# A change to a kernel

A Trainium2 kernel in raw Bass. Each change is traced through the code before it is run; then its result is given, and at the end why.

## The inputs

The reference program's inputs, by name, type and shape:

~~~text
x: float32 [1024, 512]
src: int32 [17408]
dst: int32 [17408]
L0_gnn_weight: float32 [512, 512]
L0_gnn_bias: float32 [512]
L0_ffn_gate_w: float32 [512, 16]
L0_ffn_gate_b: float32 [16]
L0_ffn_w1: float32 [16, 512, 1024]
L0_ffn_b1: float32 [16, 1024]
L0_ffn_w2: float32 [16, 1024, 512]
L0_ffn_b2: float32 [16, 512]
L0_ffn_gamma: float32 [16, 512]
L0_ffn_beta: float32 [16, 512]
L1_gnn_gate_W: float32 [512, 4]
L1_gnn_gate_b: float32 [4]
L1_gnn_Wl: float32 [4, 2, 512, 512]
L1_gnn_bl: float32 [4, 2, 512]
L1_gnn_Wr: float32 [4, 2, 512, 512]
L1_ffn_controller: float32 [512, 16, 4]
L1_ffn_f1: float32 [512, 16, 4, 32]
L1_ffn_f2: float32 [16, 4, 32, 512]
~~~

## The kernel

This version passes the check below. Parts that the changes do not touch are left out, as marked.

~~~python
from contextlib import ExitStack
import concourse.bass as bass
import concourse.mybir as mybir
P = 128
ALU = mybir.AluOpType
ACT = mybir.ActivationFunctionType
AX = mybir.AxisListType
F32 = mybir.dt.float32
F16 = mybir.dt.float16
FR = mybir.dt.float32r
I32 = mybir.dt.int32
N, D = 1024, 512
TT, DC = N // P, D // P
LN_EPS = 1e-5
class Chain:
    def __init__(self, sem):
        self.eng, self.sem, self.n = None, sem, 0
    def on(self, eng):
        self.eng = eng
        return self
    def __call__(self, ins):
        self.n += 1
        ins.then_inc(self.sem, 1)
        self.eng.wait_ge(self.sem, self.n)
class Kit:
    def __init__(self, nc, ctx):
        self.nc = nc
        self.semaphores = set()
        self.dve_chain = Chain(self.sem(ctx, "dve_own"))
        self.pool_chain = Chain(self.sem(ctx, "pool_own"))
    def sb(self, ctx, name, shape, dt=F32):
        return ctx.enter_context(self.nc.sbuf_tensor(name, shape, dt))
    def ps(self, ctx, name, shape, dt=F32):
        return ctx.enter_context(self.nc.psum_tensor(name, shape, dt))
    def sem(self, ctx, name):
        handle = ctx.enter_context(self.nc.semaphore(name))
        assert handle.num not in self.semaphores
        self.semaphores.add(handle.num)
        return handle
def rsqrt_steps(dve, step, out, var, eps, half, tmp):
    step(dve.tensor_scalar(half, var, eps, None, ALU.add))
    dve.tensor_scalar(tmp.bitcast(I32), half.bitcast(I32), 1, None, ALU.logical_shift_right)
    step(dve.tensor_scalar(half, half, -0.5, None, ALU.mult))
    step(dve.tensor_scalar(out.bitcast(I32), tmp.bitcast(I32), -1.0, float(0x5F3759DF), ALU.mult, ALU.add))
    for _ in range(3):
        if len(out.shape) == 2 and out.shape[1] == 1:
            step(dve.tensor_scalar(tmp, out, out, half, ALU.mult, ALU.mult))
        else:
            step(dve.tensor_tensor(tmp, out, out, ALU.mult))
            step(dve.tensor_tensor(tmp, tmp, half, ALU.mult))
        step(dve.scalar_tensor_tensor(out, tmp, 1.5, out, ALU.add, ALU.mult))
def row_stats(dve, st, t):
    return dve.bn_stats(st.stats[:, t, :], st.x[:, t, :])
def norm_stats(dve, step, st):
    for t in range(TT):
        ins = dve.bn_aggr(st.mv[:, t, :], st.stats[:, t, :])
    step(ins)
    step(dve.tensor_copy(st.var[:, :], st.mv[:, :, 1]))
    rsqrt_steps(dve, step, st.rstd[:, :], st.var[:, :], LN_EPS, st.half[:, :], st.tmp[:, :])
def norm_tile(dve, st, xn, t):
    return dve.tensor_scalar(xn[:, t, :], st.x[:, t, :], st.mv[:, t, 0:1], st.rstd[:, t:t + 1],
                             ALU.subtract, ALU.mult)
def product(pe, ps, left, right, n, start, stop, **kw):
    terms = [(a, b, i) for i in range(n) for a, b in ((0, 0), (0, 1), (1, 0))]
    for u, (a, b, i) in enumerate(terms):
        ins = pe.matmul(ps, left(a, i), right(b, i), start=start and u == 0, stop=stop and u == len(terms) - 1, **kw)
    return ins
E = 17408
EC = E // P
G = 5
ECP = EC + 2 * G
WD = 64
NW = N // WD
WN = WD * TT
CODE = 8
LB = 8
VISITS = 2 * G
GROUPS = -(-EC // G)
EXTRA = (GROUPS - 2) * NW
COUNT_MAX = 4095
class Persistent:
    def __init__(self, kit, ctx, graph_ctx):
# ... lines 83 to 95 left out
        self.rest_dram = kit.nc.dram_tensor("rest_dram", (P, TT, N), F32, kind="Internal").ap()
def turn_tile(pe, ps, st, t, xn_ready, xnT_ready, xnT_turned):
    pe.wait_ge(xn_ready, t + 1)
    if t >= 2:
        pe.wait_ge(xnT_ready, t - 1)
    for c in range(DC):
        ins = pe.transpose(ps[:, t % 2, c * P:(c + 1) * P], st.xn[:, t, c * P:(c + 1) * P], st.ident[:, :])
    ins.then_inc(xnT_turned, 1)
def take_tile(act, ps, st, t, xnT_ready, xnT_turned):
    act.wait_ge(xnT_turned, t + 1)
    act.activation(st.xnT[:, :, t * P:(t + 1) * P], ps[:, t % 2, :].rearrange("p (c m) -> p c m", m=P), ACT.Copy
                   ).then_inc(xnT_ready, 1)
def stage_graph(kit, st, x, src, dst, weight, bias):
    nc = kit.nc
    with ExitStack() as ctx:
# ... lines 111 to 182 left out
        with nc.Block() as block:
# ... lines 184 to 220 left out
            def _(dve):
# ... lines 222 to 294 left out
                with dve.Fori(0, extras) as i:
                    chunk = dve.value_load(extra_c[0:1, bass.ds(i, 1)], min_val=0, max_val=EC)
                    w = dve.value_load(extra_w[0:1, bass.ds(i, 1)], min_val=0, max_val=NW - 1)
                    for k in range(G):
                        dve.wait_ge(slots_free, i * G + (k + 1))
                        dve.tensor_scalar(hot_code[:, k, :], iota_16[:, :], ends[:, 1, bass.ds(chunk + k, 1)],
                                          shift[:, bass.ds(w, 1)], ALU.subtract, ALU.is_equal).then_inc(slots_full, 1)
                    dve.wait_ge(slots_free, i * G + 2 * G)
                    dve.tensor_tensor(exact[:, :, bass.ds(w * WD, WD)], exact[:, :, bass.ds(w * WD, WD)],
                                      ps_c[:, 0, :].rearrange("p (d h) -> p h d", h=TT), ALU.add
                                      ).then_inc(extra_taken, 1)
                def take_window(w):
                    dve.wait_ge(slots_free, extras * G + (w * VISITS + VISITS + G))
                    dve.tensor_tensor(exact[:, :, w * WD:(w + 1) * WD], exact[:, :, w * WD:(w + 1) * WD],
                                      ps_c[:, w % 2, :].rearrange("p (d h) -> p h d", h=TT), ALU.add
                                      ).then_inc(window_taken, 1)
                for w in range(NW):
# ... lines 312 to 314 left out
                    for i in range(VISITS):
                        dve.wait_ge(slots_free, extras * G + (w * VISITS + i + 1))
                        dve.tensor_scalar(hot_code[:, i % G, :], iota_16[:, :], ends[:, 1, bass.ds(first + i, 1)],
                                          float(-WN * w), ALU.subtract, ALU.is_equal).then_inc(slots_full, 1)
                    if w >= 1:
                        take_window(w - 1)
# ... lines 321 to 330 left out
                rsqrt_steps(dve, step, dinv[:, :], deg[:, :], 1.0, st.half[:, :], st.tmp[:, :])
                dve.nop().then_inc(dinv_ready, 1)
                dve.wait_ge(h_ready, TT)
                for t in range(TT):
# ... lines 335 to 356 left out
                with dve.If(dve.value_load(st.many[0:1, 0:1], min_val=0, max_val=1)):
                    for i in range(2 * TT):
# ... lines 359 to 362 left out
                        dve.tensor_tensor(rest[:, i % 2, :], exact[:, s, half], st.countT[:, s, half].bitcast(F32),
                                          ALU.subtract).then_inc(rest_ready, 1)
            @block.tensor
            def _(pe):
# ... lines 367 to 381 left out
                def weigh(m, c):
                    pe.wait_ge(xnT_ready, m + 1)
                    ins = pe.matmul(ps_m[:, m % 4, :], st.xnT[:, c, m * P:(m + 1) * P], wgt[:, c, :],
                                    start=c == 0, stop=c == DC - 1)
                    if c == DC - 1:
                        ins.then_inc(h_done, 1)
                def turn_count(t):
                    for half in range(2):
                        if t >= 1:
                            pe.wait_ge(turned_taken, t)
                        else:
                            pe.wait_ge(xnT_ready, TT)
                        for j in range(4):
                            ins = pe.transpose(ps_t[:, half, j * P:(j + 1) * P],
                                               exact[:, 4 * half + j, t * P:(t + 1) * P], st.ident[:, :])
                        ins.then_inc(turned, 1)
                pe.nop().then_inc(slots_free, G)
                pe.wait_ge(w_in, 32)
                pe.wait_ge(consts, 2)
                pe.wait_ge(table_ready, 1)
                def low_hot(chunk, i):
                    return hot_lo[:, bass.ds(chunk + i, 1), :].rearrange("p o m -> p (o m)")
                extras = pe.value_load(most[0:1, 0:1], min_val=1, max_val=EXTRA)
                low = pe.value_load(most[0:1, 1:2], min_val=1, max_val=EC // LB)
                pe.nop().then_inc(extra_taken, 1)
                with pe.Fori(0, extras) as i:
                    chunk = pe.value_load(extra_c[0:1, bass.ds(i, 1)], min_val=0, max_val=EC)
# ... lines 409 to 458 left out
                def low_hots(k):
                    for i in range(LB):
                        c = k * LB + i
                        ins = act.activation(away[:, k % 2, i, :], iota_16[:, 0:P], ACT.Abs, bias=ends[:, 0, c:c + 1])
                    ins.then_inc(away_ready, 1)
                    act.wait_ge(away_ready, k + 1)
                    act.activation(hot_lo[:, k * LB:(k + 1) * LB, :], away[:, k % 2, :, :], ACT.Relu,
                                   bias=1.0, scale=-1.0).then_inc(lo_ready, 1)
# ... lines 467 to 473 left out
                def take_h(m):
                    act.wait_ge(h_done, m + 1)
                    act.activation(h[:, m, :], ps_m[:, m % 4, :], ACT.Copy).then_inc(h_ready, 1)
                def take_sign(t):
                    for half in range(2):
                        act.wait_ge(turned, 2 * t + half + 1)
                        ins = act.activation(sign[:, t, half * 512:(half + 1) * 512], ps_t[:, half, :], ACT.Sign)
                    ins.then_inc(sign_ready, 1)
                    for half in range(2):
                        ins = act.activation(ps_t[:, half, :], ps_t[:, half, :], ACT.Copy,
                                             accum_out=deg_half[:, half, t:t + 1])
                    ins.then_inc(turned_taken, 1)
# ... lines 486 to 501 left out
EX, F, TOPK = 16, 1024, 2
FC = F // P
MAXT = N * TOPK // P + EX - 1
LISTS = 32
STEPS = 11
W2Q = 4
class LoopChain:
    def __init__(self, eng, sem, start):
        self.eng, self.sem, self.start, self.n = eng, sem, start, 0
    def __call__(self, ins):
        self.n += 1
        ins.then_inc(self.sem, 1)
        self.eng.wait_ge(self.sem, self.start + self.n)
def stage_moe(kit, st, gate_w, gate_b, w1, b1, w2, b2, gamma, beta):
    nc = kit.nc
    xn_dram = nc.dram_tensor("xn_dram", (N, D), F32, kind="Internal").ap()
    y_dram = nc.dram_tensor("y_dram", ((MAXT + 2) * P, D), F32, kind="Internal").ap()
    with ExitStack() as outer:
# ... lines 520 to 534 left out
        def load_w1(sp, e, b):
            sp.dma_start(w1_sb[:, b, :, :], w1[bass.ds(e, 1)].rearrange("e (c p) f -> p (e c) f", p=P)
                         ).then_inc(w1_in[b], 16)
            for i, v in enumerate((b2, gamma, beta)):
                sp.dma_start(affine[:, b, i, :], v[bass.ds(e, 1)].rearrange("e d -> (e d)").partition_broadcast(P)
                             ).then_inc(affine_in[b], 16)
        def load_w2(sp, e):
            sp.dma_start(w2_sb[:, :, :], w2[bass.ds(e, 1)].rearrange("e (f p) d -> p (e f) d", p=P)
                         ).then_inc(w2_in, 16)
        with ExitStack() as ctx:
# ... lines 545 to 555 left out
            before = sb("before", [P, P])
# ... lines 557 to 591 left out
            with nc.Block() as block:
# ... lines 593 to 608 left out
                def _(pool):
                    step = kit.pool_chain.on(pool)
                    pool.iota(iota_i[:, :], pattern=[[1, P]], base=0, channel_multiplier=0)
                    pool.iota(node_i[:, :], pattern=[[P, TT]], base=0, channel_multiplier=1)
                    step(pool.memset(before[:, :], 1.0))
                    pool.affine_select(out=before[:, :], in_=before[:, :], compare_op=ALU.is_ge, fill=0.0,
                                       base=-1, pattern=[[1, P]], channel_multiplier=-1).then_inc(consts, 1)
                    pool.wait_ge(xn_stored, 16)
                    pool.wait_ge(listed_ready, 1)
                    pool.indirect_dma_start(out=rows[:, :], out_offset=None, in_=xn_dram,
                                            in_offset=bass.IndirectOffsetOnAxis(ap=rowlist[:, 0:1], axis=0)
                                            ).then_inc(rows_in, 16)
                @block.vector
                def _(dve):
                    step = kit.dve_chain.on(dve)
                    norm_stats(dve, step, st)
                    for t in range(TT):
# ... lines 626 to 637 left out
                    for t in range(TT):
                        dve.max_index(which[:, t, :], best[:, t, :], score[:, t, :])
                    dve.tensor_tensor(gap[:, :], best[:, :, 1], best[:, :, 0], ALU.subtract).then_inc(gap_ready, 1)
                    dve.wait_ge(gap_ready, 1)
                    step(dve.tensor_copy(which_f[:, :, :], which[:, :, 0:TOPK]))
# ... lines 643 to 665 left out
                    step(dve.tensor_tensor_scan(upto[:, :], st.ones[:, 0:EX], tiles[:, :], 0.0, ALU.mult, ALU.add))
                    step(dve.tensor_tensor(start[:, :], upto[:, :], tiles[:, :], ALU.subtract))
                    dve.tensor_copy(table[0:1, 0, :], tiles[0:1, :])
                    dve.tensor_copy(table[0:1, 1, :], start[0:1, :])
# ... lines 670 to 724 left out
                def _(act):
                    for t in range(TT):
                        take_tile(act, ps_t, st, t, xnT_ready, xnT_turned)
                    for q in range(2):
                        act.wait_ge(scored_T, q + 1)
                        act.activation(scoreT[:, q * 512:(q + 1) * 512], ps_q[:, q, :], ACT.Copy
                                       ).then_inc(scoreT_ready, 1)
                    act.wait_ge(gap_ready, 1)
                    act.activation(ratio[:, :], gap[:, :], ACT.Exp).then_inc(ratio_ready, 1)
        with ExitStack() as ctx:
# ... lines 735 to 741 left out
            y = sb("y", [P, D])
            y_norm = sb("y_norm", [P, D])
            y_out = sb("y_out", [P, D])
            zeros = sb("zeros", [P, D])
            stat = sb("stat", [P, 6])
            mean = sb("mean", [P, 2])
            rs = sb("rs", [P, 3])
            ps_x = kit.ps(ctx, "ps_x", [P, DC, P])
            ps_h = kit.ps(ctx, "ps_h", [P, FC, P])
# ... lines 751 to 755 left out
            y_done, y_taken = sem("y_done"), sem("y_taken")
            y_normed, y_scaled = sem("y_normed"), sem("y_scaled")
            y_ready, y_stored = sem("y_ready"), sem("y_stored")
            own = sem("own3")
            zeros_ready, zeros_stored = sem("zeros_ready"), sem("zeros_stored")
            def expert(eng, pair, b, of_first=None):
                e = pair * 2 + b
                if of_first is None:
                    before = eng.value_load(table[0:1, 1, bass.ds(e, 1)], min_val=0, max_val=MAXT - 1)
                else:
                    before = (of_first[2] + of_first[1]).with_bounds(min_val=0, max_val=MAXT - 1)
                tiles = eng.value_load(table[0:1, 0, bass.ds(e, 1)], min_val=1, max_val=TT)
                return e, tiles, before
            with nc.Block() as block:
                @block.sync
                def _(sp):
                    sp.wait_ge(w2_ready, W2Q)
                    load_w2(sp, 1)
                    with sp.Fori(0, EX // 2 - 1) as pair:
                        this = None
                        for b in range(2):
                            this = e, tiles, before = expert(sp, pair, b, this)
                            sp.wait_ge(w2_ready, (e + 2) * W2Q)
                            load_w2(sp, e + 2)
                            sp.wait_ge(y_ready, before + tiles + 1)
                            load_w1(sp, e + 2, b)
                    _, n, before = expert(sp, EX // 2 - 1, 1)
                    sp.wait_ge(zeros_ready, 1)
                    with sp.Fori(0, before * -1 - n + (MAXT + 1)) as i:
                        tile = (before + n + 1 + i).with_bounds(min_val=0, max_val=MAXT + 1)
                        sp.dma_start(y_dram[bass.ds(tile * P, P), :], zeros[:, :]).then_inc(zeros_stored, 16)
                        sp.wait_ge(zeros_stored, (i + 1) * 16)
                @block.gpsimd
                def _(pool):
                    def gather():
                        pool.indirect_dma_start(out=rows[:, :], out_offset=None, in_=xn_dram,
                                                in_offset=bass.IndirectOffsetOnAxis(ap=index[:, :], axis=0)
                                                ).then_inc(rows_in, 16)
                    def gather_and_scale(g, pair, b):
                        pool.wait_ge(rows_turned, g + 2)
                        following = (g + 2).with_bounds(min_val=0, max_val=LISTS + 1)
                        pool.tensor_copy(index[:, :], rowlist[:, bass.ds(following, 1)]).then_inc(index_ready, 1)
                        pool.wait_ge(index_ready, 1)
                        pool.wait_ge(index_ready, g + 2)
                        gather()
                        pool.wait_ge(affine_in[b], (pair + 1) * 48)
                        pool.wait_ge(y_normed, g + 1)
                        pool.wait_ge(y_stored, (g + 1) * 16)
                        pool.tensor_tensor(y_out[:, :], y_norm[:, :], affine[:, b, 1, :], ALU.mult
                                           ).then_inc(y_scaled, 1)
                        pool.wait_ge(y_scaled, g + 1)
                        pool.tensor_tensor(y_out[:, :], y_out[:, :], affine[:, b, 2, :], ALU.add
                                           ).then_inc(y_ready, 1)
                        pool.wait_ge(y_ready, g + 2)
                    pool.wait_ge(rows_turned, 1)
                    pool.tensor_copy(index[:, :], rowlist[:, 1:2]).then_inc(index_ready, 1)
                    pool.wait_ge(index_ready, 1)
                    gather()
                    pool.memset(y_out[:, :], 0.0).then_inc(y_ready, 1)
                    with pool.Fori(0, EX // 2) as pair:
                        this = None
                        for b in range(2):
                            this = _, tiles, before = expert(pool, pair, b, this)
                            with pool.Fori(0, tiles) as j:
                                gather_and_scale(before + j, pair, b)
                    last = pool.value_load(table[0:1, 1, EX - 1:EX], min_val=0, max_val=MAXT - 1)
                    n = pool.value_load(table[0:1, 0, EX - 1:EX], min_val=1, max_val=TT)
                    pool.wait_ge(rows_in, (last + n + 2) * 16)
                    pool.tensor_tensor(y_norm[:, 0:1], affine[:, 1, 1, 0:1], affine[:, 1, 1, 0:1], ALU.mult)
                @block.tensor
                def _(pe):
                    def turn(g):
                        pe.wait_ge(rows_in, (g + 1) * 16)
                        for c in range(DC):
                            ins = pe.transpose(ps_x[:, c, :], rows[:, c * P:(c + 1) * P], st.ident[:, :])
                        ins.then_inc(rows_turned, 1)
                    turn(0)
                    with pe.Fori(0, EX // 2) as pair:
                        this = None
                        for b in range(2):
                            this = _, tiles, before = expert(pe, pair, b, this)
                            with pe.Fori(0, tiles) as j:
                                g = before + j
                                pe.wait_ge(w1_in[b], (pair + 1) * 16)
                                pe.wait_ge(rowsT_ready, g + 1)
                                for f in range(FC):
                                    if f % 4 == 0:
                                        pe.wait_ge(h_taken, (g + 1) * 2 + (f // 4 - 1))
                                    for c in range(DC):
                                        ins = pe.matmul(ps_h[:, f, :], w1_sb[:, b, c, f * P:(f + 1) * P],
# ... lines 846 to 858 left out
                def _(act):
                    def take_rows(g):
                        act.wait_ge(rows_turned, g + 1)
                        act.activation(rowsT[:, :, :], ps_x[:, :, :], ACT.Copy).then_inc(rowsT_ready, 1)
                    def store(g):
                        act.wait_ge(y_ready, g + 1)
                        act.dma_start(y_dram[bass.ds(g * P, P), :], y_out[:, :]).then_inc(y_stored, 16)
                    def split_w2(number, b):
                        act.wait_ge(w2_in, number * 16)
                        for i in range(W2Q):
                            part = slice(i * FC // W2Q, (i + 1) * FC // W2Q)
                            act.activation(w2_hl[:, b, 0, part, :], w2_sb[:, part, :], ACT.Copy).then_inc(w2_high, 1)
                    act.nop().then_inc(h_taken, 2)
                    take_rows(0)
                    split_w2(1, 0)
                    with act.Fori(0, EX // 2) as pair:
                        this = None
                        for b in range(2):
                            this = e, tiles, before = expert(act, pair, b, this)
                            with act.Fori(0, tiles) as j:
                                g = (before + j).with_bounds(min_val=0, max_val=MAXT - 1)
                                for f in range(FC):
                                    if f % 4 == 0:
                                        act.wait_ge(h_done, g * 2 + (f // 4 + 1))
                                        act.wait_ge(y_done, g + 1)
                                    ins = act.activation(hT[:, f, :], ps_h[:, f, :], ACT.Gelu,
                                                         bias=b1T[:, bass.ds(e * FC + f, 1)])
                                    if f % 4 == 3:
                                        ins.then_inc(h_taken, 1)
                                        act.wait_ge(h_taken, g * 2 + (f // 4 + 3))
                                        act.activation(hT_hl[:, 0, f - 3:f + 1, :], hT[:, f - 3:f + 1, :], ACT.Copy
                                                       ).then_inc(h_high, 1)
                                take_rows(g + 1)
                                store(g)
                                with act.If(act.value_load(first[0:1, bass.ds(g, 1)], min_val=0, max_val=1)):
                                    split_w2(e + 2, 1 - b)
                    _, n, last = expert(act, EX // 2 - 1, 1)
                    store((last + n).with_bounds(min_val=1, max_val=MAXT))
                    act.wait_ge(y_stored, (last + n + 1) * 16)
                    act.activation(hT[:, 0, 0:1], hT[:, 0, 0:1], ACT.Copy)
                @block.vector
                def _(dve):
                    dve.memset(zeros[:, :], 0.0).then_inc(zeros_ready, 1)
                    def split_w2(number, b):
                        for i in range(W2Q):
                            part = slice(i * FC // W2Q, (i + 1) * FC // W2Q)
                            dve.wait_ge(w2_high, number * W2Q + (i + 1 - W2Q))
                            dve.tensor_tensor(w2_hl[:, b, 1, part, :], w2_sb[:, part, :],
                                              w2_hl[:, b, 0, part, :].bitcast(F32), ALU.subtract).then_inc(w2_ready, 1)
                    split_w2(1, 0)
                    dve.nop().then_inc(y_taken, 1)
                    dve.nop().then_inc(y_done, 1)
                    with dve.Fori(0, EX // 2) as pair:
                        this = None
                        for b in range(2):
                            this = e, tiles, before = expert(dve, pair, b, this)
                            with dve.Fori(0, tiles) as j:
                                g = (before + j).with_bounds(min_val=0, max_val=MAXT - 1)
                                for i in range(2):
                                    dve.wait_ge(h_high, g * 2 + (i + 1))
                                    half = slice(i * 4, i * 4 + 4)
                                    dve.tensor_tensor(hT_hl[:, 1, half, :], hT[:, half, :],
                                                      hT_hl[:, 0, half, :].bitcast(F32), ALU.subtract
                                                      ).then_inc(hT_ready, 1)
                                with dve.If(dve.value_load(first[0:1, bass.ds(g, 1)], min_val=0, max_val=1)):
                                    split_w2(e + 2, 1 - b)
                                step = LoopChain(dve, own, g * STEPS)
                                dve.wait_ge(affine_in[b], (pair + 1) * 48)
                                dve.wait_ge(y_done, g + 2)
                                ins = dve.tensor_tensor(y[:, :], ps_y[:, :], affine[:, b, 0, :], ALU.add)
                                ins.then_inc(y_taken, 1)
                                dve.wait_ge(y_taken, g + 2)
                                step(dve.bn_stats(stat[:, :], y[:, :]))
                                dve.memset(rs[:, 0:1], 0.0)
                                step(dve.bn_aggr(mean[:, :], stat[:, :]))
                                rsqrt_steps(dve, step, rs[:, 0:1], mean[:, 1:2], LN_EPS, rs[:, 1:2], rs[:, 2:3])
                                dve.wait_ge(y_ready, g + 1)
                                dve.tensor_scalar(y_norm[:, :], y[:, :], mean[:, 0:1], rs[:, 0:1],
                                                  ALU.subtract, ALU.mult).then_inc(y_normed, 1)
                                dve.wait_ge(y_normed, g + 1)
                                assert step.n == STEPS
        with ExitStack() as ctx:
            sem = lambda n: kit.sem(ctx, n)
            taken = kit.sb(ctx, "taken", [P, TOPK, TT, D])
            rows_in = [sem(f"rows_in4_{i}") for i in range(TT // 2)]
            with nc.Block() as block:
                @block.gpsimd
                def _(pool):
                    for t in range(TT):
                        for k in range(TOPK):
                            pool.indirect_dma_start(out=taken[:, k, t, :], out_offset=None, in_=y_dram,
                                                    in_offset=bass.IndirectOffsetOnAxis(
                                                        ap=place[:, k, t:t + 1], axis=0)).then_inc(rows_in[t // 2], 16)
                @block.vector
                def _(dve):
                    step = kit.dve_chain.on(dve)
                    for t in range(TT):
                        dve.wait_ge(rows_in[t // 2], 64)
                        for k in range(TOPK):
                            step(dve.scalar_tensor_tensor(st.x[:, t, :], taken[:, k, t, :], weight[:, t, k:k + 1],
                                                          st.x[:, t, :], ALU.mult, ALU.add))
                        row_stats(dve, st, t)
GX, LAYERS = 4, 2
HQ = 4
def sum_rows(pe, ps, st, rows, t, many, rest, rest_in, rest_used, number, ready=None):
    for s in range(TT):
        if ready is not None:
            pe.wait_ge(ready, s + 1)
        if s == TT - 1:
            with pe.If(many):
                pe.wait_ge(rest_in, number * 16)
                for r in range(TT):
                    for part in range(2):
                        ins = pe.matmul(ps, rest[:, r, :], rows[:, part, r, :], start=False, stop=False,
                                        skip_group_check=True)
                ins.then_inc(rest_used, 1)
        for part in range(2):
            ins = pe.matmul(ps, st.countT[:, s, t * P:(t + 1) * P], rows[:, part, s, :],
                            start=s == 0 and part == 0, stop=s == TT - 1 and part == 1, skip_group_check=True)
    return ins
def load_rest(pool, st, rest, rest_in, rest_used, tiles, steps):
    many = pool.value_load(st.many[0:1, 0:1], min_val=0, max_val=1)
    with pool.If(many):
        with pool.Fori(0, steps) as step:
            with pool.Fori(0, tiles) as t:
                pool.wait_ge(rest_used, step * tiles + t + 1)
                pool.dma_start(rest[:, :, :].bitcast(F32), st.rest_dram[:, :, bass.ds(t * P, P)]).then_inc(rest_in, 16)
                pool.wait_ge(rest_in, (step * tiles + t + 1) * 16)
def stage_sage(kit, st, gate_w, gate_b, wl, bl, wr):
    nc = kit.nc
    hT_dram = nc.dram_tensor("hT_dram", (GX, 2, D, N), F32, kind="Internal").ap()
# ... lines 990 to 1003 left out
        def load_first(sp, e, b):
            for i, m in enumerate((wl, wr)):
                sp.dma_start(w[:, b, i, :, :], m[bass.ds(e, 1), 0, :, :].rearrange("e (c p) n -> p (e c) n", p=P)
                             ).then_inc(w1_in[b], 16)
        def load_h(sp, hT, e, q):
            for a in range(2):
                sp.dma_start(hT(q)[:, a, :, :].bitcast(F32),
                             hT_dram[bass.ds(e, 1), a, :, q * N // HQ:(q + 1) * N // HQ]
                             .rearrange("e (c p) n -> p (e c) n", p=P)).then_inc(h_in[q], 16)
# ... lines 1013 to 1019 left out
def load_second(sp, w, w_in, wl, wr, e):
    for i, m in enumerate((wl, wr)):
        sp.dma_start(w[:, i, :, :], m[bass.ds(e, 1), 1, :, :].rearrange("e (c p) n -> p (e c) n", p=P)
                     ).then_inc(w_in, 16)
def sage_inputs(kit, st, gate_w, gate_b, bl, prob, inv, bias, rest, xnT, meanT, xn, load_first, w1_in):
    nc = kit.nc
    with ExitStack() as ctx:
        sb = lambda *a: kit.sb(ctx, *a)
        sem = lambda n: kit.sem(ctx, n)
        xn_hl = sb("xn_hl", [P, 2, TT, D], FR)
        mean = sb("mean5", [P, 2, D])
        gw = sb("gw5", [P, DC, GX])
        gw_hl = sb("gw_hl5", [P, 2, DC, GX], FR)
# ... lines 1033 to 1046 left out
        TURNS = [("xn", 0)] + [u for t in range(1, TT) for u in (("xn", t), ("mean", t - 1))] + [("mean", TT - 1)]
        with nc.Block() as block:
            @block.sync
            def _(sp):
                sp.dma_start(gw[:, :, :], gate_w.rearrange("(c p) e -> p c e", p=P)).then_inc(loaded, 16)
                sp.dma_start(gb[:, :], gate_b.partition_broadcast(P)).then_inc(loaded, 16)
                sp.dma_start(bias_rows[:, :], bl.rearrange("e l (c p) -> (e l c) p", p=P)).then_inc(loaded, 16)
                for b in range(2):
                    load_first(sp, b, b)
                for b in range(2):
                    sp.wait_ge(w1_in[b], 32)
            @block.gpsimd
            def _(pool):
                load_rest(pool, st, rest, rest_in, rest_used, TT, 1)
            @block.vector
            def _(dve):
                step = kit.dve_chain.on(dve)
                norm_stats(dve, step, st)
                for t in range(TT):
                    norm_tile(dve, st, xn, t).then_inc(xn_ready, 1)
                for t in range(TT):
                    dve.wait_ge(high_ready, t + 1)
                    dve.tensor_tensor(xn_hl[:, 1, t, :], xn[:, t, :], xn_hl[:, 0, t, :].bitcast(F32), ALU.subtract
                                      ).then_inc(low_ready, 1)
                dve.wait_ge(gw_high, 1)
                dve.tensor_tensor(gw_hl[:, 1, :, :], gw[:, :, :], gw_hl[:, 0, :, :].bitcast(F32), ALU.subtract
                                  ).then_inc(gw_ready, 1)
                step(dve.tensor_scalar(inv[:, :], st.deg_in[:, :], 1.0, None, ALU.max))
                step(dve.reciprocal(inv[:, :], inv[:, :]))
                step(dve.scalar_tensor_tensor(inv[:, :], st.deg_in[:, :], 0.0, inv[:, :], ALU.is_gt, ALU.mult))
                for t in range(TT + 1):
                    if t < TT:
                        dve.wait_ge(sum_done, t + 1)
                        if t >= 2:
                            dve.wait_ge(turned, TURNS.index(("mean", t - 2)) + 1)
                        dve.tensor_scalar(mean[:, t % 2, :], ps_a[:, t % 2, :], inv[:, t:t + 1], None, ALU.mult
                                          ).then_inc(mean_ready, 1)
                    for what, tile in ((("xn", t),) if t < TT else ()) + ((("mean", t - 1),) if t >= 1 else ()):
                        i, out = TURNS.index((what, tile)), {"xn": xnT, "mean": meanT}[what]
                        dve.wait_ge(turned_high, i + 1)
                        dve.tensor_tensor(out[:, 1, :, tile * P:(tile + 1) * P], ps_t[:, i % 2, :, :],
                                          out[:, 0, :, tile * P:(tile + 1) * P].bitcast(F32), ALU.subtract
                                          ).then_inc(turned_low, 1)
                dve.wait_ge(bias_turned, 1)
# ... lines 1091 to 1096 left out
            def _(pe):
                def turn(what, t):
                    i = TURNS.index((what, t))
                    if i >= 2:
                        pe.wait_ge(turned_low, i - 1)
                    for c in range(DC):
                        rows = xn[:, t, c * P:(c + 1) * P] if what == "xn" else mean[:, t % 2, c * P:(c + 1) * P]
                        ins = pe.transpose(ps_t[:, i % 2, c, :], rows, st.ident[:, :])
                    ins.then_inc(turned, 1)
# ... lines 1106 to 1108 left out
                pe.transpose(ps_b[:, :], bias_rows[:, :], st.ident[0:n, 0:n]).then_inc(bias_turned, 1)
                pe.nop().then_inc(rest_used, 1)
                for t in range(TT + 1):
                    if t < TT:
# ... lines 1113 to 1117 left out
                    if t >= 1:
# ... lines 1119 to 1125 left out
                        pe.wait_ge(mean_ready, t)
                        turn("mean", t - 1)
            @block.scalar
            def _(act):
                for t in range(TT):
                    act.wait_ge(xn_ready, t + 1)
                    act.activation(xn_hl[:, 0, t, :], xn[:, t, :], ACT.Copy).then_inc(high_ready, 1)
                    if t == TT - 1:
                        act.wait_ge(loaded, 48)
                        act.activation(gw_hl[:, 0, :, :], gw[:, :, :], ACT.Copy).then_inc(gw_high, 1)
                for i, (what, t) in enumerate(TURNS):
                    out = {"xn": xnT, "mean": meanT}[what]
                    act.wait_ge(turned, i + 1)
                    act.activation(out[:, 0, :, t * P:(t + 1) * P], ps_t[:, i % 2, :, :], ACT.Copy
                                   ).then_inc(turned_high, 1)
def sage_first_layers(kit, st, wl, wr, prob, gate, bias, xnT, meanT, w, load, w_in, w2_in, hT_dram,
                      hT_first, load_h, stored):
    nc = kit.nc
    PAIRS = GX // 2
    UNITS = [(b, j) for b in range(2) for j in range(DC)]
    def over_pairs(eng, body):
        with eng.Fori(0, PAIRS - 1) as pair:
            body(pair, False)
        body(PAIRS - 1, True)
    with ExitStack() as ctx:
# ... lines 1151 to 1168 left out
        with nc.Block() as block:
            @block.sync
            def _(sp):
                def store(pair, b, j):
                    u = (pair * 2 + b) * DC + j
                    sp.wait_ge(low, u * 2 + 4)
                    sp.dma_start(hT_dram[bass.ds(pair * 2 + b, 1), :, j * P:(j + 1) * P, :]
                                 .rearrange("e a p n -> p (e a) n"), h_hl[:, j % 2, :, :].bitcast(F32)
                                 ).then_inc(stored[j % 2], 16)
# ... lines 1178 to 1194 left out
            def _(pool):
                pool.iota(iota_i[:, :], pattern=[[1, GX]], base=0, channel_multiplier=0).then_inc(consts, 1)
            @block.scalar
            def _(act):
                def split_w(pair, b, j):
                    if j == 0:
                        act.wait_ge(w_in[b], (pair + 1) * 32)
                    act.wait_ge(done, ((pair * 2 + b) * DC + j) * 2 + 1)
                    act.activation(w_hl[:, j % 2, 0, :, :, :].rearrange("p i c m -> p (i c) m"),
                                   w[:, b, :, :, j * P:(j + 1) * P].rearrange("p i c m -> p (i c) m"),
                                   ACT.Copy).then_inc(w_high, 1)
                def relu(pair, b, j):
                    u = (pair * 2 + b) * DC + j
                    for q in range(2):
# ... lines 1209 to 1216 left out
                        act.activation(h_hl[:, j % 2, 0, q * 512:(q + 1) * 512], h[:, q, :], ACT.Copy
                                       ).then_inc(high, 1)
                def body(pair, last):
                    act.activation(bias_now[:, :], bias[:, bass.ds(pair * (2 * LAYERS * DC), 2 * LAYERS * DC)],
                                   ACT.Copy).then_inc(bias_moved, 1)
                    act.wait_ge(bias_moved, pair + 1)
                    for b, j in UNITS:
                        if (b, j) != UNITS[-1]:
                            split_w(pair, *UNITS[b * DC + j + 1])
                        elif not last:
                            split_w(pair + 1, 0, 0)
                        if last and b == 1 and j == 0:
                            act.wait_ge(logits, 1)
                            act.activation(prob[:, :, 0:GX], prob[:, :, 0:GX], ACT.Exp).then_inc(exp_done, 1)
                        relu(pair, b, j)
                for slot in range(2):
                    act.nop().then_inc(stored[slot], 16)
                split_w(0, 0, 0)
                over_pairs(act, body)
            @block.vector
            def _(dve):
                def split_w(u, b, j):
                    dve.wait_ge(w_high, u + 1)
                    dve.tensor_tensor(w_hl[:, j % 2, 1, :, :, :].rearrange("p i c m -> p (i c) m"),
                                      w[:, b, :, :, j * P:(j + 1) * P].rearrange("p i c m -> p (i c) m"),
                                      w_hl[:, j % 2, 0, :, :, :].rearrange("p i c m -> p (i c) m")
                                      .bitcast(F32), ALU.subtract).then_inc(w_ready, 1)
                def softmax(step):
                    step(dve.tensor_copy(iota[:, :], iota_i[:, :]))
                    step(dve.tensor_reduce(peak[:, :], prob[:, :, 0:GX], AX.X, ALU.max))
                    dve.tensor_tensor(prob[:, :, 0:GX], prob[:, :, 0:GX],
                                      peak[:, :].unsqueeze(2).broadcast_to([P, TT, GX]), ALU.subtract
                                      ).then_inc(logits, 1)
                def choose(step):
# ... lines 1251 to 1261 left out
                    for k in range(TOPK):
# ... lines 1263 to 1267 left out
                        else:
                            step(dve.tensor_tensor(pick[:, :, :], pick[:, :, :], prob[:, :, 0:GX], ALU.mult))
                            step(dve.tensor_tensor(gate[:, :, :], gate[:, :, :], pick[:, :, :], ALU.add))
                def body(pair, last):
                    for b, j in UNITS:
                        u = (pair * 2 + b) * DC + j
                        if (b, j) != UNITS[-1]:
                            split_w(u + 1, *UNITS[b * DC + j + 1])
                        elif not last:
                            split_w(u + 1, 0, 0)
                        for q in range(2):
                            dve.wait_ge(high, u * 2 + (q + 1))
                            half = h_hl[:, j % 2, :, q * 512:(q + 1) * 512]
                            dve.tensor_tensor(half[:, 1, :], h[:, q, :], half[:, 0, :].bitcast(F32),
                                              ALU.subtract).then_inc(low, 1)
                        if last and b == 0 and j == 2:
                            dve.wait_ge(consts, 1)
# ... lines 1285 to 1288 left out
                step = kit.dve_chain.on(dve)
                dve.nop().then_inc(low, 2)
                split_w(0, 0, 0)
                over_pairs(dve, body)
            @block.tensor
            def _(pe):
                pe.nop().then_inc(done, 3)
                pe.nop().then_inc(relued, 4)
                def body(pair, last):
                    for b, j in UNITS:
                        u = (pair * 2 + b) * DC + j
                        pe.wait_ge(w_ready, u + 1)
                        for q in range(2):
                            pe.wait_ge(relued, u * 2 + (q + 1))
                            product(pe, ps[:, (2 * j + q) % 4, :],
                                    lambda a, i: w_hl[:, j % 2, a, i // DC, i % DC, :],
                                    lambda a, i: (meanT, xnT)[i // DC][:, a, i % DC, q * 512:(q + 1) * 512],
                                    2 * DC, True, True).then_inc(done, 1)
                over_pairs(pe, body)
def sage_second_layers(kit, st, wl, wr, bl, gate, inv, rest, w, w_in, hT_first, load_h, h_in, stored):
    nc = kit.nc
    with ExitStack() as ctx:
# ... lines 1311 to 1326 left out
        def over_experts(eng, body):
            with eng.Fori(0, GX - 1) as e:
                body(e, False)
            body(GX - 1, True)
        with nc.Block() as block:
            @block.sync
            def _(sp):
                def load_bias(e, b):
                    sp.dma_start(bias[:, b, :], bl[bass.ds(e, 1), 1, :].rearrange("e d -> (e d)")
                                 .partition_broadcast(P)).then_inc(bias_in, 16)
# ... lines 1337 to 1350 left out
            def _(pool):
                load_rest(pool, st, rest, rest_in, rest_used, TT, GX)
            @block.scalar
            def _(act):
                def split_w(number, i):
                    act.wait_ge(w_in, number)
                    act.activation(w_hl[:, i, 0, :, :], w[:, i, :, :], ACT.Copy).then_inc(w_high, 1)
                split_w(32, 0)
                def body(e, last):
                    for t in range(TT):
                        act.wait_ge(hw_done, e * TT + (t + 1))
# ... lines 1362 to 1373 left out
            def _(dve):
                def split_w(number, i):
                    dve.wait_ge(w_high, number)
                    dve.tensor_tensor(w_hl[:, i, 1, :, :], w[:, i, :, :], w_hl[:, i, 0, :, :].bitcast(F32),
                                      ALU.subtract).then_inc(w_ready, 1)
                split_w(1, 0)
                dve.nop().then_inc(r_taken, 2)
                def body(e, last):
                    step = LoopChain(dve, own, e * (2 * TT))
                    def add(t):
                        dve.wait_ge(relued, e * TT + (t + 1))
                        step(dve.tensor_tensor(st.x[:, t, :], st.x[:, t, :], z[:, t % 2, :], ALU.add))
                        if last:
                            row_stats(dve, st, t)
                    for t in range(TT):
                        dve.wait_ge(hw_high, e * TT + (t + 1))
                        dve.tensor_tensor(hw[:, 1, t, :], ps_w[:, t % 2, :], hw[:, 0, t, :].bitcast(F32),
                                          ALU.subtract).then_inc(hw_ready, 1)
                        if t == 0:
                            split_w(e * 2 + 2, 1)
                    for t in range(TT):
# ... lines 1395 to 1400 left out
                        dve.wait_ge(z_ready, e * TT + (t + 1))
                        dve.nop().then_inc(r_taken, 1)
                        if t >= 1:
                            add(t - 1)
# ... lines 1405 to 1410 left out
            def _(pe):
                many = pe.value_load(st.many[0:1, 0:1], min_val=0, max_val=1)
                pe.nop().then_inc(rest_used, 1)
                pe.nop().then_inc(hw_ready, 2)
                def body(e, last):
                    TQ = TT // HQ
# ... lines 1417 to 1435 left out
TG, SE, SF = 16, 64, 32
NG = N // TG
GT = P // TG
QC = SE * SF // P
TIE = 1e-6
QB = 4
QQ = QC // QB
GS = GT * 4
# ... lines 1444 to 1493 left out
            def _(sp):
                sp.dma_start(ctl[:, :, :], controller.rearrange("(c p) e s -> p c (e s)", p=P)).then_inc(loaded, 16)
                sp.dma_start(f1_sb[:, :, :], f1.rearrange("(c p) e s f -> p c (e s f)", p=P)).then_inc(f_in, 16)
                sp.wait_ge(taken_done, TT * DC)
                sp.dma_start(f2_sb[:, :, :], f2.rearrange("e s f d -> (e s f) d")
                             .rearrange("(q p) d -> p q d", p=P)).then_inc(f2_in, 16)
                for t in range(TT):
                    sp.wait_ge(out_ready, t + 1)
                    sp.dma_start(out[t * P:(t + 1) * P, :], st.x[:, t, :]).then_inc(out_stored, 16)
                sp.wait_ge(out_stored, TT * 16)
# ... lines 1504 to 1630 left out
                def spend(t):
                    for q in range(QQ):
                        if t == 0:
                            pe.wait_ge(hidden_ready, q + 1)
                            pe.wait_ge(f2_in, 16)
                        else:
                            pe.wait_ge(z_ready, (t - 1) * QQ + q + 1)
                        for b in range(QB):
                            ins = pe.matmul(ps_w[b * GS:(b + 1) * GS, q, :], hidden[:, q * QB + b, t, :],
                                            f2_sb[:, q * QB + b, :], start=True, stop=True,
                                            tile_position=(0, b * GS), skip_group_check=True)
                        ins.then_inc(z_done, 1)
# ... lines 1643 to 1683 left out
def gnn_ffn_kernel(nc, x, src, dst, weights, out):
    with ExitStack() as ctx:
        kit = Kit(nc, ctx)
        with ExitStack() as graph_ctx:
            st = Persistent(kit, ctx, graph_ctx)
            stage_graph(kit, st, x, src, dst, *weights[0:2])
            stage_moe(kit, st, *weights[2:10])
            stage_sage(kit, st, *weights[10:15])
        stage_sets(kit, st, *weights[15:18], out)
_INS = ["x", "src", "dst", "L0_gnn_weight", "L0_gnn_bias", "L0_ffn_gate_w", "L0_ffn_gate_b", "L0_ffn_w1", "L0_ffn_b1",
        "L0_ffn_w2", "L0_ffn_b2", "L0_ffn_gamma", "L0_ffn_beta", "L1_gnn_gate_W", "L1_gnn_gate_b", "L1_gnn_Wl",
        "L1_gnn_bl", "L1_gnn_Wr", "L1_ffn_controller", "L1_ffn_f1", "L1_ffn_f2"]
def kernel(**inputs):
# ... lines 1697 to 1701 left out
    for name in _INS:
        a = np.ascontiguousarray(inputs[name])
        arrays[f"in_{name}"] = a
        args.append(nc.dram_tensor(f"in_{name}", a.shape, mybir.dt.from_np(a.dtype), kind="ExternalInput").ap())
    out = nc.dram_tensor("out_0", (N, D), F32, kind="ExternalOutput").ap()
# ... lines 1707 to 1710 left out
~~~

## The check

Each version is built for the chip and then run in the instruction-level simulator with its race detector on. The run must end, and the outputs must be finite and agree with the reference within bounds. A version can fail by a data race, a semaphore race, a deadlock, NaN or inf, wrong values, a read of memory that it has not written, or a refusal by the build. The simulator fills memory that was never written with NaN and refuses most reads of bytes that still belong to an earlier tile.

## Change 1, to the kernel above

~~~diff
--- before.py
+++ after.py
@@ -799,7 +799,7 @@
                         pool.wait_ge(index_ready, g + 2)
                         gather()
                         pool.wait_ge(affine_in[b], (pair + 1) * 48)
-                        pool.wait_ge(y_normed, g + 1)
+                        pool.wait_ge(y_normed, g + 2)
                         pool.wait_ge(y_stored, (g + 1) * 16)
                         pool.tensor_tensor(y_out[:, :], y_norm[:, :], affine[:, b, 1, :], ALU.mult
                                            ).then_inc(y_scaled, 1)
@@ -908,6 +908,13 @@
                     split_w2(1, 0)
                     dve.nop().then_inc(y_taken, 1)
                     dve.nop().then_inc(y_done, 1)
+                    def norm():
+                        return dve.tensor_scalar(y_norm[:, :], y[:, :], mean[:, 0:1], rs[:, 0:1],
+                                                 ALU.subtract, ALU.mult).then_inc(y_normed, 1)
+                    step = kit.dve_chain.on(dve)
+                    dve.memset(mean[:, :], 0.0)
+                    dve.memset(rs[:, :], 0.0)
+                    step(dve.memset(y[:, :], 0.0))
                     with dve.Fori(0, EX // 2) as pair:
                         this = None
                         for b in range(2):
@@ -920,6 +927,9 @@
                                     dve.tensor_tensor(hT_hl[:, 1, half, :], hT[:, half, :],
                                                       hT_hl[:, 0, half, :].bitcast(F32), ALU.subtract
                                                       ).then_inc(hT_ready, 1)
+                                    if i == 0:
+                                        dve.wait_ge(y_ready, g + 1)
+                                        norm()
                                 with dve.If(dve.value_load(first[0:1, bass.ds(g, 1)], min_val=0, max_val=1)):
                                     split_w2(e + 2, 1 - b)
                                 step = LoopChain(dve, own, g * STEPS)
@@ -932,11 +942,8 @@
                                 dve.memset(rs[:, 0:1], 0.0)
                                 step(dve.bn_aggr(mean[:, :], stat[:, :]))
                                 rsqrt_steps(dve, step, rs[:, 0:1], mean[:, 1:2], LN_EPS, rs[:, 1:2], rs[:, 2:3])
-                                dve.wait_ge(y_ready, g + 1)
-                                dve.tensor_scalar(y_norm[:, :], y[:, :], mean[:, 0:1], rs[:, 0:1],
-                                                  ALU.subtract, ALU.mult).then_inc(y_normed, 1)
-                                dve.wait_ge(y_normed, g + 1)
                                 assert step.n == STEPS
+                    norm()
         with ExitStack() as ctx:
             sem = lambda n: kit.sem(ctx, n)
             taken = kit.sb(ctx, "taken", [P, TOPK, TT, D])
~~~

### Trace

1. The diff, hunk by hunk.
 - Hunk 1 (gpsimd, `gather_and_scale`): the wait on `y_normed` goes from `g + 1` to `g + 2`. It guards the read of `y_norm`.
 - Hunk 2 (vector, before the loop): defines `norm()`, which reads `y`, `mean`, `rs`, writes `y_norm` and increments `y_normed`. It adds memsets of `mean`, `rs` and `y`, the last stepped on `dve_chain`.
 - Hunk 3 (vector, in tile g after the first `hT_ready` half): adds `dve.wait_ge(y_ready, g + 1)` and `norm()`.
 - Hunk 4 (vector, end of tile g): removes the wait on `y_ready`, the old `tensor_scalar` and the wait `y_normed >= g + 1`. After the loops, one last `norm()` is added with no wait before it.

2. What the change intends. The norm of tile g moves into the vector trip of tile g + 1. Trip 0 normalizes the zeroed `y`, a dummy, and the final `norm()` handles the last tile. The dummy adds one to `y_normed`, so tile g's real result is announced at `y_normed` = g + 2. Hunk 1 matches: dummy gives 1, tile 0 gives 2, tile 1 gives 3.

3. Are the new memset operands initialized before the dummy norm reads them? `dve.memset(mean[:, :], 0.0)` covers [P, 2] and `dve.memset(rs[:, :], 0.0)` covers [P, 3]. Only the third memset is stepped, on `y`. The chain object continues its own count, `self.n += 1` with a wait for that same number, so the count agrees. The two earlier memsets precede `y`'s on the one vector queue, which the Trainium skill's tensor engine page calls strict FIFO, and the chain waits for the third to finish. Several vector instructions follow before `norm()`: the `split_w2` subtractions and the first `hT_hl` subtraction. The dummy value is (0 - 0) * 0 = 0, so it is finite. No fault here.

4. Does a tile's `norm()` read completed statistics? `y` is followed by `dve.wait_ge(y_taken, g + 2)`. `mean` comes from a stepped `bn_aggr`, and the last write of `rs[:, 0:1]` is the stepped `scalar_tensor_tensor` of `rsqrt_steps`. STEPS stays consistent: 1 `bn_stats`, 1 `bn_aggr`, and in `rsqrt_steps` 3 before the loop plus 3 times 2, giving 11. The removed norm was never stepped, so the assert still holds.

5. The removed `dve.wait_ge(y_normed, g + 1)` also kept the norm's reads of `y` ahead of the next write of `y`. Now `norm()` in trip g reads `y`, `mean` and `rs`, and later in the same trip `dve.tensor_tensor(y[:, :], ps_y[:, :], ...)` writes `y`. Is that a race? Both are on the vector queue, with another `hT_hl` subtraction between them. The vector page states that the next op does not start until the pipe empties, as a start-to-start matter and not as data visibility for a later read. Here the earlier instruction reads and the later one writes, so the stale-read warning does not bear on it. This one is ordered by another route: that subtraction's `hT_ready` covers the norm's read, PE needs it before its `y_done` for tile g, and vector waits `y_done >= g + 2` before it writes `y`.

6. The two waits on `y_ready` and `y_normed` must now be run together. The producers of `y_ready` are, on gpsimd, `pool.memset(y_out[:, :], 0.0).then_inc(y_ready, 1)` and, once per tile, the final add `.then_inc(y_ready, 1)`. The count after tile g is confirmed by `pool.wait_ge(y_ready, g + 2)`: one for the memset plus g + 1 adds. The producers of `y_normed` are the calls of `norm()`.

7. Trip 0. Pool sets `y_ready` = 1 by the memset. Vector, g = 0: first half, then `wait_ge(y_ready, 1)` is met, and the dummy `norm()` brings `y_normed` to 1. The trip then computes `y`, `mean` and `rs` for tile 0 and ends without another norm. Scalar `store(0)` waits `y_ready >= 1` and stores the zero tile, bringing `y_stored` to 16. Pool, `gather_and_scale(0)`: after the gather it stops at `pool.wait_ge(y_normed, g + 2)`, which is 2.

8. Trip 1. Vector, g = 1: after the first half, `dve.wait_ge(y_ready, g + 1)` asks for 2. Which instruction raises `y_ready` from 1 to 2? Only the add at the end of `gather_and_scale(0)`. That add lies behind Pool's wait for `y_normed >= 2`. And which instruction raises `y_normed` from 1 to 2? The `norm()` that stands immediately after this vector wait. Each waits for the other.

9. Could another path break the cycle? The final `norm()` stands after the loops, which vector cannot leave. The printed scalar code only waits on `y_ready`. Lines 846 to 858 of the tensor part are left out, but an extra increment there would contradict Pool's exact `g + 2` count and the stores' use of `y_ready` as proof that `y_out` is written. A second trip is certain: `tiles` has `min_val=1` and EX is 16, so there are at least 16 trips.

10. A middle trip shows the same relation. At tile 10, vector asks for `y_ready >= 11`, which is the add of `gather_and_scale(9)`; that asks for `y_normed >= 11`, which is the norm of trip 10. Before the change Pool asked for 10 there, already given by trip 9. So the shifted wait in vector is one too high throughout. The last trip fails alike, though it is never reached.

11. Other places. The final `norm()` has no wait on `y_ready` before it. It would overwrite `y_norm` while Pool may still be reading it for the preceding tile, unless the wait in the last trip covered that. In the last trip G, `y_ready >= G + 1` means `gather_and_scale(G - 1)` is done, as the code is numbered, so that read would be covered. It is moot, since the run stops earlier.

12. Weighing. The memsets, the statistics and the write of `y` after the norm all close. The wait cycle between vector's `y_ready >= 2` and Pool's `y_normed >= 2` is met at trip 1 on every schedule, and no printed instruction outside the pair can release it. Scalar, tensor and sync then stall in turn. The forecast is a deadlock.

Verdict before the run: it deadlocks (chance of passing: 3 in 100).

### Result

The version deadlocked.

~~~text
DeadlockException: Deadlock detected!
simulate(): machine quiescent with 30 timeline(s) still parked — deadlock:
  core 0 I-12250: parked on SemWait { wait: SyncWait { sync_type: semaphore, id: 173, ant_name: Some("y_normed"), wait_mode: sem_ge_reg, wait_value: None, wait_reg: Some("Pool_tmp_5897") }, receive_overhead_ns: 8 }
  core 0 I-12306: parked on SemWait { wait: SyncWait { sync_type: semaphore, id: 175, ant_name: Some("y_ready"), wait_mode: sem_ge_reg, wait_value: None, wait_reg: Some("Activation_tmp_6471") }, receive_overhead_ns: 4 }
  core 0 I-5748: parked on SemWait { wait: SyncWait { sync_type: semaphore, id: 175, ant_name: Some("y_ready"), wait_mode: sem_ge_reg, wait_value: None, wait_reg: Some("SP_tmp_5745") }, receive_overhead_ns: 0 }
  core 0 I-6258: parked on SemWait { wait: SyncWait { sync_type: semaphore, id: 170, ant_name: Some("hT_ready"), wait_mode: sem_ge_reg, wait_value: None, wait_reg: Some("PE_tmp_6255") }, receive_overhead_ns: 29 }
~~~

## Trying a fix

Step 8 found it: Pool's I-12250 is parked on `y_normed`, and the shifted vector wait on `y_ready` closes the cycle. `y_ready >= g + 1` must follow trip g's `norm()`. At the trip's end it still protects `y_norm` before the next norm, the final one included.

~~~diff
--- before.py
+++ after.py
@@ -929,5 +929,4 @@
                                                       ).then_inc(hT_ready, 1)
                                     if i == 0:
-                                        dve.wait_ge(y_ready, g + 1)
                                         norm()
                                 with dve.If(dve.value_load(first[0:1, bass.ds(g, 1)], min_val=0, max_val=1)):
@@ -943,4 +942,5 @@
                                 step(dve.bn_aggr(mean[:, :], stat[:, :]))
                                 rsqrt_steps(dve, step, rs[:, 0:1], mean[:, 1:2], LN_EPS, rs[:, 1:2], rs[:, 2:3])
+                                dve.wait_ge(y_ready, g + 1)
                                 assert step.n == STEPS
                     norm()
~~~

At the end of trip g the vector wait needs the add for tile g - 1, whose `y_normed >= g + 1` trip g's norm has already supplied. The next norm then follows Pool's read of `y_norm`, and the final norm is covered too. The remaining risk is a stall in left-out tensor lines. Chance of passing: 88 in 100.

The patched version passed the check.

The pass confirms that the wait cycle is gone and that no race shows on `y` or `y_norm`, though the patched version was not run on a chip. The patch cures the fault and keeps the norm one trip later. It orders slightly more than it must: the next trip's first `hT_hl` subtraction stands behind Pool's add for tile g - 1, as it did before the change, while only the next `norm()` needs an order there, and only behind Pool's read of `y_norm`, in the multiply before that add. No further place needs mending.

## Why change 1 failed

The rule, from the code, is that two queues deadlock when each wait needs an increment queued behind the other. Before the change the same vector wait stood ahead of the norm of tile g, and Pool's add for tile g - 1 needed only a norm already issued in the trip before. A chip would hang too: the Trainium skill's page on debugging hangs lists unsatisfiable semaphore waits as a cause.

The trace in hindsight. The forecast was right. Step 8 decided it, with the counts of steps 7 and 10, which recount correctly. Step 3 is false: "the `split_w2` subtractions and the first `hT_hl` subtraction" do not both follow the memsets. `split_w2(1, 0)` stands before them, so only the first `hT_hl` subtraction lies between them and the dummy norm. The patched version covers the final `norm()` of step 11 with a wait that can be met, since its wait at the end of the last trip stands after that trip's norm and before the final `norm()`. Step 9 rested in part on the left-out tensor lines; the deadlock settles that no hidden increment broke the cycle.

To carry over. When a producer moves one trip later in a software pipeline and its consumer's wait is raised by one, recount the producer's own back-pressure wait: it must ask for the consumer step that freed the buffer, and for none that needs a producer call queued behind the wait. Either a lower count or a later place for the wait can give this. Check also that the epilogue call is covered by such a wait.
